# A change to a kernel

A Trainium2 kernel in raw Bass. Each change is traced through the code before it is run; then its result is given, and at the end why.

## The inputs

From the reference program:

~~~python
kernel_name = 'mk_seq_preln_d1_jaxref_r8_0cb931'
~~~

The reference program's inputs, by name, type and shape:

~~~text
L0_attn_x: float32 [4, 512, 128]
L0_attn_W_B: float32 [128, 128]
L0_attn_b_B: float32 [128]
L0_attn_W_C: float32 [128, 128]
L0_attn_b_C: float32 [128]
L0_attn_W_dt1: float32 [128, 32]
L0_attn_b_dt1: float32 [32]
L0_attn_W_dt2: float32 [32, 128]
L0_attn_b_dt2: float32 [128]
L0_attn_omega_base: float32 [128]
L0_attn_D: float32 [128]
L0_attn_W_out: float32 [128, 128]
L0_attn_b_out: float32 [128]
L0_ffn_Wr: float32 [8, 128]
L0_ffn_W1: float32 [8, 512, 128]
L0_ffn_W2: float32 [8, 128, 512]
L0_ffn_W3: float32 [8, 512, 128]
~~~

## The kernel

This version passes the check below. Parts that the changes do not touch are left out, as marked.

~~~python
from contextlib import ExitStack
import math
import numpy as np
import concourse.bass as bass
from concourse import mybir
P = 128
F32 = mybir.dt.float32
F32R = mybir.dt.float32r
BF16 = mybir.dt.bfloat16
I32 = mybir.dt.int32
U32 = mybir.dt.uint32
ALU = mybir.AluOpType
ACT = mybir.ActivationFunctionType
AX = mybir.AxisListType
BATCH, SEQ, DIM = 4, 512, 128
TOKENS = BATCH * SEQ
NT = TOKENS // P
TB = SEQ // P
EXPERTS, FF = 8, 512
NE = EXPERTS - 1
KF = FF // P
TILES = (TOKENS + NE * (P - 1)) // P
REGION = NT
TAIL = TILES - TOKENS // P
SORTED = NE * REGION + TAIL
ROW = DIM + 2
TOKENS_OFF = 2 * TOKENS
EPS = 1e-5
SET_LN_EXP, SET_SILU_SIN = 6, 18
MAGIC = 1.5 * 2.0 ** 23
ZROWS = 2
TWO_PI = 6.283185
def build(nc, x, vecs, b_dt1, rows, w_b, w_c, w_dt1t, w_dt2, w_out, w_rt, w_ff, out, scratch):
    with ExitStack() as ctx:
        def sb(name, shape, dt=F32):
            return ctx.enter_context(nc.sbuf_tensor(name, shape, dt))
        def sem(name):
            return ctx.enter_context(nc.semaphore(name))
        bank = [ctx.enter_context(nc.psum_tensor(f"bank{i}", [P, 512], F32)) for i in range(8)]
        wB, wC, wO = sb("wB", [P, DIM]), sb("wC", [P, DIM]), sb("wO", [P, DIM])
        wd1t, wd2, bd1 = sb("wd1t", [32, DIM]), sb("wd2", [32, DIM]), sb("bd1", [32, 1])
        wdt, bdt = sb("wdt", [P, DIM]), sb("bdt", [P, 1])
        wR = sb("wR", [P, EXPERTS])
        w_e0 = sb("w_e0", [P, 3 * FF])
        stage = sb("stage", [P, 2, 3 * FF])
        vec = sb("vec", [P, 4])
        turn = sb("turn", [P, 1])
        RANKS_AT = TB * EXPERTS
        half_pi = sb("half_pi", [P, 1])
        row = sb("row", [P, 2, DIM])
        ident = sb("ident", [P, P])
# ... lines 52 to 57 left out
        mv = sb("mv", [P, NT, 2])
        rstd, vpe = sb("rstd", [P, NT]), sb("vpe", [P, NT])
# ... lines 60 to 62 left out
        xnT = sb("xnT", [P, TOKENS])
        one = sb("one", [P, SEQ])
# ... lines 65 to 67 left out
        xn2S = sb("xn2S", [P, SEQ])
        pay = sb("pay", [P, NT, ROW])
        sil = sb("sil", [P, 2, FF])
        hT0 = sb("hT0", [P, KF, SEQ])
        y0T = sb("y0T", [P, SEQ])
        y0 = xnT[:].rearrange("p (j d) -> p j d", d=DIM)
# ... lines 74 to 92 left out
        SPLIT = 2 * 3 * FF
        HELD = 5
        with ExitStack() as early:
            def eb(name, shape, dt=F32):
                return early.enter_context(nc.sbuf_tensor(name, shape, dt))
            eb("held", [P, HELD * SPLIT])
            r_pos = eb("r_pos", [P, TOKENS])
            r_log = eb("r_log", [P, TOKENS])
            r_abs, cum, kph, tph = (eb(n, [P, SEQ]) for n in ("r_abs", "cum", "kph", "tph"))
            names = ("nf", "naf", "sn", "cs", "cc", "csn", "mr", "mi", "ret")
            nf, naf, sn, cs, cc, csn, mr, mi, ret = (eb(n, [P, SEQ]) for n in names)
            cont = eb("cont", [P, TOKENS])
            CmT = eb("CmT", [P, TOKENS])
        wx = sb("wx", [P, NE, 2, 3 * FF], F32R)
        xs = sb("xs", [P, 2, ROW])
        xh, xl = sb("xh", [P, 2, P], F32R), sb("xl", [P, 2, P], F32R)
        hN = sb("hN", [P, 2, FF])
        hh, hl = sb("hh", [P, 2, FF], F32R), sb("hl", [P, 2, FF], F32R)
        ys = sb("ys", [P, TILES * DIM])
        s_xb = [sem(f"s_x{b}") for b in range(BATCH)]
        s_w, s_v, s_e0, s_zero, w_hi, w_lo = (sem(n) for n in ("s_w", "s_v", "s_e0", "s_zero", "w_hi", "w_lo"))
        s_st = [sem("s_st0"), sem("s_st1")]
        c_ones, c_id, c_pool, c_dve = sem("c_ones"), sem("c_id"), sem("c_pool"), sem("c_dve")
        zeros_set, seen_set, tok_set = sem("zeros_set"), sem("seen_set"), sem("tok_set")
        wdt_mm, wdt_sb, bdt_sb = sem("wdt_mm"), sem("wdt_sb"), sem("bdt_sb")
        ln1_var, ln1_rstd, dstep = sem("ln1_var"), sem("ln1_rstd"), sem("dstep")
        xn_ready, xn_T, xnT_ready = sem("xn_ready"), sem("xn_T"), sem("xnT_ready")
        dt_mm, b_mm, c_mm = sem("dt_mm"), sem("b_mm"), sem("c_mm")
        pos_done, abs_done, exp_done, log_done = sem("pos_done"), sem("abs_done"), sem("exp_done"), sem("log_done")
        cont_done, cm_done, pstep, base_done = sem("cont_done"), sem("cm_done"), sem("pstep"), sem("base_done")
        nf_done, naf_done, sin_done, cos_done = sem("nf_done"), sem("naf_done"), sem("sin_done"), sem("cos_done")
        ret_done, y_mm, x2_done = sem("ret_done"), sem("y_mm"), sem("x2_done")
        ln2_var, ln2_rstd, xn2_done = sem("ln2_var"), sem("ln2_rstd"), sem("xn2_done")
        xn2S_ready = sem("xn2S_ready")
        xn2_T, xn2T_ready, pay_done, lg_mm = sem("xn2_T"), sem("xn2T_ready"), sem("pay_done"), sem("lg_mm")
        h_mm, sil_done, h_done, down0_mm = sem("h_mm"), sem("sil_done"), sem("h_done"), sem("down0_mm")
        y0T_ready, y0_T = sem("y0T_ready"), sem("y0_T")
# ... lines 130 to 133 left out
        base_out, s_base = sem("base_out"), sem("s_base")
# ... lines 135 to 138 left out
        def batch(t, b):
            return t[:, bass.ds(b * SEQ, SEQ)]
        def tiles(t, b):
            return t[:, bass.ds(b * TB, TB), :]
        def hold(eng):
            eng.wait_ge(c_id, 1)
        scr_tiles = scratch.rearrange("(t p) c -> t p c", p=P)
        block = ctx.enter_context(nc.Block())
        @block.sync
        def _(sp):
            for b in range(BATCH):
                sp.dma_start(xt[:, b * TB:(b + 1) * TB, :],
                             x[b * SEQ:(b + 1) * SEQ, :].rearrange("(j p) d -> p j d", p=P)).then_inc(s_xb[b], 16)
            sp.dma_start(row[:], rows.partition_broadcast(P)).then_inc(s_v, 16)
            sp.wait_ge(s_w, 16 * 8)
            sp.dma_start(w_e0[:], w_ff[:, 0:3 * FF]).then_inc(s_e0, 16)
            def load_expert(e):
                sp.dma_start(stage[:, (e - 1) % 2, :], w_ff[:, e * 3 * FF:(e + 1) * 3 * FF]).then_inc(s_st[(e - 1) % 2], 16)
            load_expert(1)
            load_expert(2)
            sp.wait_ge(zeros_set, 1)
            sp.dma_start(scratch.rearrange("(p t c) d -> p t (c d)", p=P, c=ZROWS),
                         zrow[:].rearrange("p (o c) -> p o c", o=1).to_broadcast([P, SORTED // ZROWS, ZROWS * ROW])).then_inc(s_zero, 16)
            for e in range(3, EXPERTS):
                sp.wait_ge(w_lo, e - 2)
                load_expert(e)
            def load_tile(t, q):
                place = sp.value_load(place_of[0:1, bass.ds(t, 1)], min_val=0, max_val=SORTED - 1)
                sp.dma_start(xs[:, q, :], scr_tiles[bass.ds(place, 1)].rearrange("o p c -> (o p) c")).then_inc(s_xs[q], 16)
            sp.wait_ge(places_ready, 1)
            sp.wait_ge(s_sort, 16 * NT)
            for t in range(2):
                load_tile(t, t)
            sp.wait_ge(base_out, BATCH)
            sp.dma_start(out.rearrange("(j p) d -> p j d", p=P), y0).then_inc(s_base, 16)
            with sp.Fori(1, TILES // 2) as i:
                for q in range(2):
                    t = 2 * i + q
                    sp.wait_ge(xs_T, t - 1)
                    sp.wait_ge(dgate, t - 1)
                    sp.wait_ge(dtok, t - 1)
                    load_tile(t, q)
        @block.gpsimd
        def _(pool):
# ... lines 183 to 189 left out
            pool.affine_select(out=tri[:], in_=ones_bf[:], compare_op=ALU.is_ge, fill=0.0, base=-1,
                               pattern=[[1, P]], channel_multiplier=-1).then_inc(c_pool, 1)
            pool.memset(half_pi[:], math.pi / 2).then_inc(c_pool, 1)
            pool.memset(zrow[:], 0.0).then_inc(zeros_set, 1)
            pool.wait_ge(ln1_var, 1)
            for b in range(BATCH):
                of = slice(b * TB, (b + 1) * TB)
                pool.tensor_tensor(rstd[:, of], vpe[:, of], minus_half[:, of], ALU.pow).then_inc(ln1_rstd, 1)
            pool.iota(eidx[:], pattern=[[0, TB], [1, NE]], base=0, channel_multiplier=0,
                      allow_small_or_imprecise_dtypes=True).then_inc(c_pool, 1)
            pool.iota(starts[:], pattern=[[REGION, NE]], base=0, channel_multiplier=0,
# ... lines 201 to 219 left out
            def low_parts(e):
                pool.wait_ge(w_hi, e)
                pool.tensor_tensor(wx[:, e - 1, 1, :], stage[:, (e - 1) % 2, :],
                                   wx[:, e - 1, 0, :].bitcast(F32), ALU.subtract).then_inc(w_lo, 1)
            def sort_rows(b):
                pool.wait_ge(pay_gate, b + 1)
                pool.wait_ge(pay_done, b + 1)
                pool.wait_ge(pos_ready, b + 1)
                for j in range(b * TB, (b + 1) * TB):
                    pool.indirect_dma_start(scratch, bass.IndirectOffsetOnAxis(pos_i[:, j:j + 1], 0),
                                            pay[:, j, :], None).then_inc(s_sort, 16)
            low_parts(1)
            low_parts(2)
            for b, experts in enumerate(((3,), (4,), (5,), (6, 7))):
                pool.wait_ge(ln2_var, b + 1)
                pool.tensor_tensor(rstd[:, 0:TB], vpe[:, 0:TB], minus_half[:, 0:TB], ALU.pow).then_inc(ln2_rstd, 1)
                if b == 1:
                    pool.wait_ge(tok_set, 1)
                    pool.wait_ge(s_zero, 16)
                if b:
                    sort_rows(b - 1)
                for e in experts:
                    low_parts(e)
            sort_rows(BATCH - 1)
            pool.wait_ge(s_base, 16)
            for t in range(TILES):
                pool.wait_ge(dtok, t + 1)
                pool.wait_ge(dy, t + 1)
                pool.indirect_dma_start(out, bass.IndirectOffsetOnAxis(ytok[:, t:t + 1], 0),
                                        ys[:, t * DIM:(t + 1) * DIM], None, bounds_check=TOKENS - 1,
                                        oob_is_err=False, compute_op=ALU.add).then_inc(s_out, 16)
            pool.wait_ge(s_out, 16 * TILES)
        @block.scalar
        def _(act):
            for dst, src in ((wd1t, w_dt1t), (wd2, w_dt2), (bd1, b_dt1), (vec, vecs), (wB, w_b), (wC, w_c),
                             (wO, w_out), (wR, w_rt)):
                act.dma_start(dst[:], src).then_inc(s_w, 16)
            def load_table(which):
                act.add_instruction(mybir.InstLoadActFuncSet(
                    name=nc.get_next_instruction_name(), act_func_set_id=which, ins=[], outs=[]))
            load_table(SET_LN_EXP)
            act.wait_ge(wdt_mm, 1)
            act.activation(wdt[:], bank[1][:, 0:DIM], ACT.Copy).then_inc(wdt_sb, 1)
            def keep_turned(b, q):
                hold(act)
                act.wait_ge(xn_T, b + 1)
                act.activation(batch(xnT, b), bank[4 * q][:], ACT.Copy).then_inc(xnT_ready, 1)
            def softplus_and_c(b):
                act.wait_ge(dt_mm, b + 1)
                act.wait_ge(bdt_sb, 1)
                act.activation(r_abs[:], bank[1][:], ACT.Abs, bias=bdt[:, 0:1]).then_inc(abs_done, 1)
                hold(act)
                act.wait_ge(abs_done, b + 1)
                act.activation(batch(r_log, b), r_abs[:], ACT.Exp, scale=-1.0).then_inc(exp_done, 1)
                hold(act)
                act.wait_ge(exp_done, b + 1)
                act.activation(batch(r_log, b), batch(r_log, b), ACT.Ln, bias=1.0).then_inc(log_done, 1)
                hold(act)
                act.wait_ge(c_mm, b + 1)
                act.activation(batch(CmT, b), bank[3][:], ACT.Identity, bias=vec[:, 1:2]).then_inc(cm_done, 1)
            keep_turned(0, 0)
            keep_turned(1, 1)
            softplus_and_c(0)
            keep_turned(2, 0)
            softplus_and_c(1)
            keep_turned(3, 1)
            softplus_and_c(2)
            softplus_and_c(3)
            load_table(SET_SILU_SIN)
            def phase(b, first=False):
                act.wait_ge(nf_done, b + 1)
                if not first:
                    act.wait_ge(ret_done, b)
                act.activation(naf[:], nf[:], ACT.Abs).then_inc(naf_done, 1)
                act.activation(sn[:], nf[:], ACT.Sin, scale=-TWO_PI).then_inc(sin_done, 1)
                act.wait_ge(naf_done, b + 1)
                act.activation(cs[:], naf[:], ACT.Sin, scale=-TWO_PI, bias=half_pi[:, 0:1]).then_inc(cos_done, 1)
            def high_parts(e):
                q = (e - 1) % 2
                act.wait_ge(s_st[q], 16 * ((e + 1) // 2))
                act.activation(wx[:, e - 1, 0, :], stage[:, q, :], ACT.Copy).then_inc(w_hi, 1)
# ... lines 301 to 315 left out
            def keep_y0(b):
                act.wait_ge(down0_mm, KF * (b + 1))
                if b:
                    act.wait_ge(y0_T, b)
                act.activation(y0T[:], bank[7][:], ACT.Copy).then_inc(y0T_ready, 1)
            def exponentials(b):
                load_table(SET_LN_EXP)
                act.wait_ge(z_ready, b + 1)
                act.activation(tiles(ex, b), tiles(ex, b), ACT.Exp).then_inc(rt_exp, 1)
                load_table(SET_SILU_SIN)
# ... lines 326 to 397 left out
        @block.tensor
        def _(pe):
            mm = pe.matmul
            pe.wait_ge(s_w, 16 * 8)
            mm(bank[1][:, 0:DIM], wd1t[:], wd2[:], start=True, stop=True)
            mm(bank[1][:, DIM:DIM + 1], wd2[:], bd1[:], start=True, stop=True).then_inc(wdt_mm, 1)
            pe.wait_ge(c_id, 1)
            pe.wait_ge(wdt_sb, 1)
            pe.wait_ge(bdt_sb, 1)
            def turn(b, first=False):
                pe.wait_ge(xn_ready, b + 1)
                if not first:
                    pe.wait_ge(xnT_ready, b - 1)
                for j in range(TB):
                    last = pe.transpose(bank[4 * (b % 2)][:, j * P:(j + 1) * P], xn[:, b * TB + j, :], ident[:])
                last.then_inc(xn_T, 1)
            def project(b, first=False):
                pe.wait_ge(xnT_ready, b + 1)
                if not first:
                    pe.wait_ge(abs_done, b)
                    pe.wait_ge(pos_done, b)
                mm(bank[1][:], wdt[:], batch(xnT, b), start=True, stop=True).then_inc(dt_mm, 1)
                if not first:
                    pe.wait_ge(cont_done, b)
                mm(bank[2][:], wB[:], batch(xnT, b), start=True, stop=True).then_inc(b_mm, 1)
                if not first:
                    pe.wait_ge(cm_done, b)
                mm(bank[3][:], wC[:], batch(xnT, b), start=True, stop=True).then_inc(c_mm, 1)
            for b in range(BATCH):
                turn(b, b < 2)
                if b:
                    project(b - 1, b == 1)
            project(BATCH - 1)
            def out_proj(b, first=False):
                pe.wait_ge(ret_done, b + 1)
                if not first:
                    pe.wait_ge(x2_done, b)
                for j in range(TB):
                    last = mm(bank[4][:, j * DIM:(j + 1) * DIM], ret[:, j * P:(j + 1) * P], wO[:], start=True, stop=True)
                last.then_inc(y_mm, 1)
            def turn2(b, first=False):
                pe.wait_ge(xn2_done, b + 1)
                if not first:
                    pe.wait_ge(xn2S_ready, b)
                for j in range(TB):
                    last = pe.transpose(bank[5][:, j * P:(j + 1) * P], xn2[:, j, :], ident[:])
                last.then_inc(xn2_T, 1)
            def logits(b, first=False):
                pe.wait_ge(xn2S_ready, b + 1)
                if not first:
                    pe.wait_ge(z_ready, b)
                    pe.wait_ge(rank_read, b)
                for j in range(TB):
                    last = mm(bank[6][:, j * EXPERTS:(j + 1) * EXPERTS], xn2S[:, j * P:(j + 1) * P], wR[:], start=True, stop=True)
                last.then_inc(lg_mm, 1)
            def hidden0(b, k):
                if b or k >= 2:
                    pe.wait_ge(h_done, KF * b + k - 1)
                pair = 2 * (k % 2)
                mm(bank[pair][:], w_e0[:, k * P:(k + 1) * P], batch(xn2T, b), start=True, stop=True)
                mm(bank[pair + 1][:], w_e0[:, FF + k * P:FF + (k + 1) * P], batch(xn2T, b), start=True, stop=True).then_inc(h_mm, 1)
            def down0(b, k):
                pe.wait_ge(h_done, KF * b + k + 1)
                if b and k == 0:
                    pe.wait_ge(base_out, b)
                mm(bank[7][:], w_e0[:, 2 * FF + k * DIM:2 * FF + (k + 1) * DIM], hT0[:, k, :],
                   start=(k == 0), stop=(k == KF - 1)).then_inc(down0_mm, 1)
            def turn_y0(b):
                pe.wait_ge(y0T_ready, b + 1)
                for j in range(TB):
                    last = pe.transpose(bank[7][:, j * P:(j + 1) * P], y0T[:, j * P:(j + 1) * P], ident[:])
                last.then_inc(y0_T, 1)
            def ranks(b):
                pe.wait_ge(oh_done, b + 1)
                pe.wait_ge(z_ready, b + 1)
                if b:
                    pe.wait_ge(seen_done, b)
                else:
                    pe.wait_ge(seen_set, 1)
                at = RANKS_AT
                past = seen[:].rearrange("p (o e) -> p o e", o=1).to_broadcast([P, TB, NE])
                mm(bank[6][:, at:at + TB * NE], tri[:], tiles(oh, b), start=True, stop=False)
                mm(bank[6][:, at:at + TB * NE], ones_bf[:], past, start=False, stop=False)
                for j in range(TB - 1):
                    after = oh[:, b * TB + j:b * TB + j + 1, :].to_broadcast([P, TB - 1 - j, NE])
                    last = mm(bank[6][:, at + (j + 1) * NE:at + TB * NE], ones_bf[:], after, start=False, stop=(j == TB - 2))
                if b == BATCH - 1:
                    at += TB * NE
                    mm(bank[6][:, at:at + NE], ones_bf[:], seen[:], start=True, stop=False)
                    for j in range(TB):
                        last = mm(bank[6][:, at:at + NE], ones_bf[:], oh[:, b * TB + j, :], start=False, stop=(j == TB - 1))
                last.then_inc(rank_mm, 1)
            out_proj(0, True)
            turn2(0, True)
            logits(0, True)
            pe.wait_ge(s_e0, 16)
            pe.wait_ge(pos_done, BATCH)
            pe.wait_ge(cont_done, BATCH)
            pe.wait_ge(cm_done, BATCH)
            for b in range(1, BATCH):
                out_proj(b)
                if b >= 2:
# ... lines 500 to 504 left out
                down0(b - 1, 0)
                hidden0(b - 1, 2)
                logits(b)
                down0(b - 1, 1)
                hidden0(b - 1, 3)
                down0(b - 1, 2)
                down0(b - 1, 3)
# ... lines 512 to 525 left out
            PARTS = ((0, 0), (1, 0), (0, 1))
            def weights(e, part, at, n):
                return wx[:, bass.ds(e, 1), part, at:at + n].rearrange("p o n -> p (o n)")
            def up(bk, m, e, t, q):
                for n, (low, part) in enumerate(PARTS):
                    last = mm(bank[bk][:], (xh, xl)[low][:, q, :], weights(e, part, m * FF, FF), start=(n == 0), stop=(n == 2))
                return last
            def expert(t):
                return pe.value_load(expert_of[0:1, bass.ds(t, 1)], min_val=0, max_val=NE - 1)
# ... lines 535 to 586 left out
        def _(dve):
            count = [0]
            def link(ins):
                count[0] += 1
                ins.then_inc(dstep, 1)
                dve.wait_ge(dstep, count[0])
            def statistics(n):
                for j in range(n):
                    last = dve.bn_aggr(mv[:, j, :], st[:, j, :])
                link(last)
                return dve.tensor_scalar(vpe[:, 0:n], mv[:, 0:n, 1:2].rearrange("p n o -> p (n o)"), EPS, None, ALU.add)
            for b in range(BATCH):
                dve.wait_ge(s_xb[b], 16)
                for j in range(b * TB, (b + 1) * TB):
                    last = dve.bn_stats(st[:, j:j + 1, :], xt[:, j:j + 1, :])
            link(last)
            statistics(NT).then_inc(ln1_var, 1)
            dve.wait_ge(wdt_sb, 1)
            dve.tensor_tensor(bdt[:], bank[1][:, DIM:DIM + 1], vec[:, 2:3], ALU.add).then_inc(bdt_sb, 1)
            dve.tensor_scalar(turn[:], vec[:, 3:4], 1.0 / (2.0 * math.pi), None, ALU.mult).then_inc(c_dve, 1)
            def normalise(b):
                dve.wait_ge(ln1_rstd, b + 1)
                for j in range(b * TB, (b + 1) * TB):
                    last = dve.tensor_scalar(xn[:, j, :], xt[:, j, :], mv[:, j, 0:1], rstd[:, j:j + 1],
                                             ALU.subtract, ALU.mult)
                last.then_inc(xn_ready, 1)
            def contents(b):
                dve.wait_ge(abs_done, b + 1)
                dve.tensor_scalar(batch(r_pos, b), bank[1][:], bdt[:, 0:1], 0.0, ALU.add, ALU.max).then_inc(pos_done, 1)
                dve.wait_ge(b_mm, b + 1)
                dve.scalar_tensor_tensor(out=batch(cont, b), in0=bank[2][:], scalar=vec[:, 0:1], in1=batch(xnT, b),
                                         op0=ALU.add, op1=ALU.mult).then_inc(cont_done, 1)
            for b in range(BATCH):
                normalise(b)
            def phases(b):
                dve.wait_ge(log_done, b + 1)
                link(dve.tensor_tensor_scan(cum[:], batch(r_pos, b), batch(r_log, b), 0.0, ALU.add, ALU.add))
                dve.tensor_scalar(tph[:], cum[:], turn[:, 0:1], None, ALU.mult)
                link(dve.tensor_scalar(kph[:], cum[:], turn[:, 0:1], MAGIC, ALU.mult, ALU.add))
                if b:
                    dve.wait_ge(sin_done, b)
                    dve.wait_ge(naf_done, b)
                dve.scalar_tensor_tensor(out=nf[:], in0=kph[:], scalar=MAGIC, in1=tph[:],
                                         op0=ALU.subtract, op1=ALU.subtract).then_inc(nf_done, 1)
            def memory_sin(b):
                dve.wait_ge(sin_done, b + 1)
                link(dve.tensor_tensor(csn[:], batch(cont, b), sn[:], ALU.mult))
                link(dve.tensor_tensor_scan(mi[:], one[:], csn[:], 0.0, ALU.mult, ALU.add))
            def memory_cos(b):
                dve.wait_ge(cos_done, b + 1)
                link(dve.tensor_tensor(cc[:], batch(cont, b), cs[:], ALU.mult))
                link(dve.tensor_tensor_scan(mr[:], one[:], cc[:], 0.0, ALU.mult, ALU.add))
            def retrieve(b):
                link(dve.tensor_tensor(csn[:], mi[:], sn[:], ALU.mult))
                link(dve.tensor_tensor(cc[:], mr[:], cs[:], ALU.mult))
                link(dve.tensor_tensor(mr[:], cc[:], csn[:], ALU.add))
                dve.wait_ge(cm_done, b + 1)
                if b:
                    dve.wait_ge(y_mm, b)
                dve.tensor_tensor(ret[:], mr[:], batch(CmT, b), ALU.mult).then_inc(ret_done, 1)
            def residual(b):
                dve.wait_ge(y_mm, b + 1)
                dve.wait_ge(base_done, b + 1)
                dve.tensor_tensor(tiles(x2, b), bank[4][:].rearrange("p (j d) -> p j d", j=TB), tiles(xt, b),
                                  ALU.add).then_inc(x2_done, 1)
                dve.wait_ge(x2_done, b + 1)
                for j in range(TB):
                    last = dve.bn_stats(st[:, j:j + 1, :], x2[:, b * TB + j:b * TB + j + 1, :])
                link(last)
                statistics(TB).then_inc(ln2_var, 1)
            def normalise2(b):
                dve.wait_ge(ln2_rstd, b + 1)
                if b:
                    dve.wait_ge(xn2_T, b)
                    dve.wait_ge(pay_done, b)
                for j in range(TB):
                    last = dve.tensor_scalar(xn2[:, j, :], x2[:, b * TB + j, :], mv[:, j, 0:1], rstd[:, j:j + 1],
                                             ALU.subtract, ALU.mult)
                last.then_inc(xn2_done, 1)
            def over(t, n):
                return t[:].rearrange("p (j o) -> p j o", o=1).to_broadcast([P, TB, n])
# ... lines 668 to 686 left out
            def count_seen(b):
                link(dve.tensor_reduce(seen_b[:], tiles(oh, b).rearrange("p j e -> p e j"), AX.X, ALU.add))
                dve.tensor_tensor(seen[:], seen[:], seen_b[:], ALU.add).then_inc(seen_done, 1)
# ... lines 690 to 704 left out
            def hidden0(b, k):
                dve.wait_ge(sil_done, KF * b + k + 1)
                if b:
                    dve.wait_ge(down0_mm, KF * (b - 1) + k + 1)
                dve.tensor_tensor(hT0[:, k, :], sil[:, k % 2, :], bank[2 * (k % 2) + 1][:], ALU.mult).then_inc(h_done, 1)
            def add_expert0(b):
                dve.wait_ge(y0_T, b + 1)
                for j in range(TB):
                    last = dve.scalar_tensor_tensor(out=y0[:, b * TB + j, :], in0=bank[7][:, j * P:(j + 1) * P],
                                                    scalar=g0[:, b * TB + j:b * TB + j + 1], in1=x2[:, b * TB + j, :],
                                                    op0=ALU.mult, op1=ALU.add)
                last.then_inc(base_out, 1)
            dve.wait_ge(c_dve, 1)
            dve.wait_ge(c_ones, 4)
            contents(0)
            contents(1)
            phases(0)
            contents(2)
            contents(3)
            memory_sin(0)
# ... lines 725 to 778 left out
            def token(t, q, i):
                dve.wait_ge(s_xs[q], 16 * (i + 1))
                dve.tensor_scalar(ytok[:, bass.ds(t, 1)], xs[:, q, DIM + 1:DIM + 2], float(TOKENS_OFF), None,
                                  ALU.add).then_inc(dtok, 1)
# ... lines 783 to 821 left out
_OUT = (BATCH, SEQ, DIM)
def kernel(**a):
    import concourse.bacc as _bacc
    from concourse.bass_utils import run_bass_kernel_spmd as _run
    def col(v):
        return np.ascontiguousarray(np.asarray(v).reshape(-1, 1))
    w1, w2, w3 = (np.asarray(a["L0_ffn_" + n]) for n in ("W1", "W2", "W3"))
    put = {
        "x": np.asarray(a["L0_attn_x"]).reshape(TOKENS, DIM),
        "vecs": np.concatenate([col(a["L0_attn_" + n]) for n in ("b_B", "b_C", "b_dt2", "omega_base")], axis=1),
        "b_dt1": col(a["L0_attn_b_dt1"]),
        "rows": np.stack([np.asarray(a["L0_attn_D"]), np.asarray(a["L0_attn_b_out"])]),
        "w_b": np.asarray(a["L0_attn_W_B"]),
        "w_c": np.asarray(a["L0_attn_W_C"]),
        "w_dt1t": np.asarray(a["L0_attn_W_dt1"]).T,
        "w_dt2": np.asarray(a["L0_attn_W_dt2"]),
        "w_out": np.asarray(a["L0_attn_W_out"]),
        "w_rt": np.asarray(a["L0_ffn_Wr"]).T,
        "w_ff": np.stack([w1.transpose(2, 0, 1), w3.transpose(2, 0, 1),
                          w2.reshape(EXPERTS, DIM, KF, P).transpose(3, 0, 2, 1).reshape(P, EXPERTS, FF)],
                         axis=2).reshape(P, EXPERTS * 3 * FF),
# ... lines 843 to 845 left out
    for name, v in put.items():
        v = np.ascontiguousarray(v)
        arrays[name + "_in"] = v
        args.append(nc.dram_tensor(name + "_in", v.shape, mybir.dt.from_np(v.dtype), kind="ExternalInput").ap())
    out = nc.dram_tensor("out_0", [TOKENS, DIM], F32, kind="ExternalOutput").ap()
    scratch = nc.dram_tensor("sorted_rows", [SORTED * P, ROW], F32, kind="Internal").ap()
# ... lines 852 to 855 left out
~~~

## The check

Each version is built for the chip and then run in the instruction-level simulator with its race detector on. The run must end, and the outputs must be finite and agree with the reference within bounds. A version can fail by a data race, a semaphore race, a deadlock, NaN or inf, wrong values, a read of memory that it has not written, or a refusal by the build. The simulator fills memory that was never written with NaN and refuses most reads of bytes that still belong to an earlier tile.

## Change 1, to the kernel above

~~~diff
--- before.py
+++ after.py
@@ -12,7 +12,7 @@
 ALU = mybir.AluOpType
 ACT = mybir.ActivationFunctionType
 AX = mybir.AxisListType
-BATCH, SEQ, DIM = 4, 512, 128
+BATCH, SEQ, DIM, DT_RANK = 4, 512, 128, 32
 TOKENS = BATCH * SEQ
 NT = TOKENS // P
 TB = SEQ // P
@@ -30,20 +30,22 @@
 MAGIC = 1.5 * 2.0 ** 23
 ZROWS = 2
 TWO_PI = 6.283185
-def build(nc, x, vecs, b_dt1, rows, w_b, w_c, w_dt1t, w_dt2, w_out, w_rt, w_ff, out, scratch):
+def build(nc, x, rows, w_dt, w_att, w_ff, out, scratch):
     with ExitStack() as ctx:
         def sb(name, shape, dt=F32):
             return ctx.enter_context(nc.sbuf_tensor(name, shape, dt))
         def sem(name):
             return ctx.enter_context(nc.semaphore(name))
         bank = [ctx.enter_context(nc.psum_tensor(f"bank{i}", [P, 512], F32)) for i in range(8)]
-        wB, wC, wO = sb("wB", [P, DIM]), sb("wC", [P, DIM]), sb("wO", [P, DIM])
-        wd1t, wd2, bd1 = sb("wd1t", [32, DIM]), sb("wd2", [32, DIM]), sb("bd1", [32, 1])
+        wd = sb("wd", [DT_RANK, 2 * DIM + 1])
+        wd1t, wd2, bd1 = wd[:, 0:DIM], wd[:, DIM:2 * DIM], wd[:, 2 * DIM:2 * DIM + 1]
         wdt, bdt = sb("wdt", [P, DIM]), sb("bdt", [P, 1])
-        wR = sb("wR", [P, EXPERTS])
+        wa = sb("wa", [P, 3 * DIM + EXPERTS + 4])
+        wB, wC, wO = (wa[:, n * DIM:(n + 1) * DIM] for n in range(3))
+        wR = wa[:, 3 * DIM:3 * DIM + EXPERTS]
+        vec = wa[:, 3 * DIM + EXPERTS:]
         w_e0 = sb("w_e0", [P, 3 * FF])
         stage = sb("stage", [P, 2, 3 * FF])
-        vec = sb("vec", [P, 4])
         turn = sb("turn", [P, 1])
         RANKS_AT = TB * EXPERTS
         half_pi = sb("half_pi", [P, 1])
@@ -99,10 +101,9 @@
             r_pos = eb("r_pos", [P, TOKENS])
             r_log = eb("r_log", [P, TOKENS])
             r_abs, cum, kph, tph = (eb(n, [P, SEQ]) for n in ("r_abs", "cum", "kph", "tph"))
-            names = ("nf", "naf", "sn", "cs", "cc", "csn", "mr", "mi", "ret")
-            nf, naf, sn, cs, cc, csn, mr, mi, ret = (eb(n, [P, SEQ]) for n in names)
+            names = ("nf", "naf", "sn", "cs", "cc", "csn", "mr", "mi", "mis", "ret")
+            nf, naf, sn, cs, cc, csn, mr, mi, mis, ret = (eb(n, [P, SEQ]) for n in names)
             cont = eb("cont", [P, TOKENS])
-            CmT = eb("CmT", [P, TOKENS])
         wx = sb("wx", [P, NE, 2, 3 * FF], F32R)
         xs = sb("xs", [P, 2, ROW])
         xh, xl = sb("xh", [P, 2, P], F32R), sb("xl", [P, 2, P], F32R)
@@ -110,7 +111,7 @@
         hh, hl = sb("hh", [P, 2, FF], F32R), sb("hl", [P, 2, FF], F32R)
         ys = sb("ys", [P, TILES * DIM])
         s_xb = [sem(f"s_x{b}") for b in range(BATCH)]
-        s_w, s_v, s_e0, s_zero, w_hi, w_lo = (sem(n) for n in ("s_w", "s_v", "s_e0", "s_zero", "w_hi", "w_lo"))
+        s_w, s_wd, s_v, s_e0, s_zero, w_hi, w_lo = (sem(n) for n in ("s_w", "s_wd", "s_v", "s_e0", "s_zero", "w_hi", "w_lo"))
         s_st = [sem("s_st0"), sem("s_st1")]
         c_ones, c_id, c_pool, c_dve = sem("c_ones"), sem("c_id"), sem("c_pool"), sem("c_dve")
         zeros_set, seen_set, tok_set = sem("zeros_set"), sem("seen_set"), sem("tok_set")
@@ -119,7 +120,8 @@
         xn_ready, xn_T, xnT_ready = sem("xn_ready"), sem("xn_T"), sem("xnT_ready")
         dt_mm, b_mm, c_mm = sem("dt_mm"), sem("b_mm"), sem("c_mm")
         pos_done, abs_done, exp_done, log_done = sem("pos_done"), sem("abs_done"), sem("exp_done"), sem("log_done")
-        cont_done, cm_done, pstep, base_done = sem("cont_done"), sem("cm_done"), sem("pstep"), sem("base_done")
+        cont_done, pstep, base_done = sem("cont_done"), sem("pstep"), sem("base_done")
+        csn_done, cc_done, mi_done, mis_done = sem("csn_done"), sem("cc_done"), sem("mi_done"), sem("mis_done")
         nf_done, naf_done, sin_done, cos_done = sem("nf_done"), sem("naf_done"), sem("sin_done"), sem("cos_done")
         ret_done, y_mm, x2_done = sem("ret_done"), sem("y_mm"), sem("x2_done")
         ln2_var, ln2_rstd, xn2_done = sem("ln2_var"), sem("ln2_rstd"), sem("xn2_done")
@@ -143,6 +145,7 @@
         def hold(eng):
             eng.wait_ge(c_id, 1)
         scr_tiles = scratch.rearrange("(t p) c -> t p c", p=P)
+        DT_BANK, B_BANK, DOWN0_BANK = (1, 2, 3, 5), (6, 7, 1, 2), (7, 7, 7, 4)
         block = ctx.enter_context(nc.Block())
         @block.sync
         def _(sp):
@@ -150,7 +153,7 @@
                 sp.dma_start(xt[:, b * TB:(b + 1) * TB, :],
                              x[b * SEQ:(b + 1) * SEQ, :].rearrange("(j p) d -> p j d", p=P)).then_inc(s_xb[b], 16)
             sp.dma_start(row[:], rows.partition_broadcast(P)).then_inc(s_v, 16)
-            sp.wait_ge(s_w, 16 * 8)
+            sp.wait_ge(s_w, 16)
             sp.dma_start(w_e0[:], w_ff[:, 0:3 * FF]).then_inc(s_e0, 16)
             def load_expert(e):
                 sp.dma_start(stage[:, (e - 1) % 2, :], w_ff[:, e * 3 * FF:(e + 1) * 3 * FF]).then_inc(s_st[(e - 1) % 2], 16)
@@ -191,9 +194,9 @@
                                pattern=[[1, P]], channel_multiplier=-1).then_inc(c_pool, 1)
             pool.memset(half_pi[:], math.pi / 2).then_inc(c_pool, 1)
             pool.memset(zrow[:], 0.0).then_inc(zeros_set, 1)
-            pool.wait_ge(ln1_var, 1)
             for b in range(BATCH):
                 of = slice(b * TB, (b + 1) * TB)
+                pool.wait_ge(ln1_var, b + 1)
                 pool.tensor_tensor(rstd[:, of], vpe[:, of], minus_half[:, of], ALU.pow).then_inc(ln1_rstd, 1)
             pool.iota(eidx[:], pattern=[[0, TB], [1, NE]], base=0, channel_multiplier=0,
                       allow_small_or_imprecise_dtypes=True).then_inc(c_pool, 1)
@@ -228,14 +231,33 @@
                 for j in range(b * TB, (b + 1) * TB):
                     pool.indirect_dma_start(scratch, bass.IndirectOffsetOnAxis(pos_i[:, j:j + 1], 0),
                                             pay[:, j, :], None).then_inc(s_sort, 16)
+            def turned_contents(b):
+                pool.wait_ge(cont_done, b + 1)
+                pool.wait_ge(sin_done, b + 1)
+                if b:
+                    pool.wait_ge(mi_done, b)
+                    pool.wait_ge(ret_done, b)
+                pool.tensor_tensor(csn[:], batch(cont, b), sn[:], ALU.mult).then_inc(csn_done, 1)
+                pool.wait_ge(cos_done, b + 1)
+                pool.tensor_tensor(cc[:], batch(cont, b), cs[:], ALU.mult).then_inc(cc_done, 1)
+            def retrieved_sin(b):
+                pool.wait_ge(mi_done, b + 1)
+                pool.tensor_tensor(mis[:], mi[:], sn[:], ALU.mult).then_inc(mis_done, 1)
+            turned_contents(0)
+            retrieved_sin(0)
             low_parts(1)
-            low_parts(2)
-            for b, experts in enumerate(((3,), (4,), (5,), (6, 7))):
+            turned_contents(1)
+            for b, experts in enumerate(((2, 3), (4,), (5,), (6, 7))):
                 pool.wait_ge(ln2_var, b + 1)
                 pool.tensor_tensor(rstd[:, 0:TB], vpe[:, 0:TB], minus_half[:, 0:TB], ALU.pow).then_inc(ln2_rstd, 1)
                 if b == 1:
                     pool.wait_ge(tok_set, 1)
                     pool.wait_ge(s_zero, 16)
+                if b == 0:
+                    retrieved_sin(1)
+                elif b + 1 < BATCH:
+                    turned_contents(b + 1)
+                    retrieved_sin(b + 1)
                 if b:
                     sort_rows(b - 1)
                 for e in experts:
@@ -251,40 +273,33 @@
             pool.wait_ge(s_out, 16 * TILES)
         @block.scalar
         def _(act):
-            for dst, src in ((wd1t, w_dt1t), (wd2, w_dt2), (bd1, b_dt1), (vec, vecs), (wB, w_b), (wC, w_c),
-                             (wO, w_out), (wR, w_rt)):
-                act.dma_start(dst[:], src).then_inc(s_w, 16)
+            act.dma_start(wd[:], w_dt).then_inc(s_wd, 16)
+            act.dma_start(wa[:], w_att).then_inc(s_w, 16)
             def load_table(which):
                 act.add_instruction(mybir.InstLoadActFuncSet(
                     name=nc.get_next_instruction_name(), act_func_set_id=which, ins=[], outs=[]))
             load_table(SET_LN_EXP)
             act.wait_ge(wdt_mm, 1)
-            act.activation(wdt[:], bank[1][:, 0:DIM], ACT.Copy).then_inc(wdt_sb, 1)
-            def keep_turned(b, q):
-                hold(act)
+            act.activation(wdt[:], bank[6][:, 0:DIM], ACT.Copy).then_inc(wdt_sb, 1)
+            def keep_turned(b):
                 act.wait_ge(xn_T, b + 1)
-                act.activation(batch(xnT, b), bank[4 * q][:], ACT.Copy).then_inc(xnT_ready, 1)
-            def softplus_and_c(b):
+                act.activation(batch(xnT, b), bank[4 * (b % 2)][:], ACT.Copy).then_inc(xnT_ready, 1)
+            def softplus(b):
                 act.wait_ge(dt_mm, b + 1)
                 act.wait_ge(bdt_sb, 1)
-                act.activation(r_abs[:], bank[1][:], ACT.Abs, bias=bdt[:, 0:1]).then_inc(abs_done, 1)
-                hold(act)
+                act.activation(r_abs[:], bank[DT_BANK[b]][:], ACT.Abs, bias=bdt[:, 0:1]).then_inc(abs_done, 1)
                 act.wait_ge(abs_done, b + 1)
                 act.activation(batch(r_log, b), r_abs[:], ACT.Exp, scale=-1.0).then_inc(exp_done, 1)
-                hold(act)
                 act.wait_ge(exp_done, b + 1)
                 act.activation(batch(r_log, b), batch(r_log, b), ACT.Ln, bias=1.0).then_inc(log_done, 1)
-                hold(act)
-                act.wait_ge(c_mm, b + 1)
-                act.activation(batch(CmT, b), bank[3][:], ACT.Identity, bias=vec[:, 1:2]).then_inc(cm_done, 1)
-            keep_turned(0, 0)
-            keep_turned(1, 1)
-            softplus_and_c(0)
-            keep_turned(2, 0)
-            softplus_and_c(1)
-            keep_turned(3, 1)
-            softplus_and_c(2)
-            softplus_and_c(3)
+            keep_turned(0)
+            keep_turned(1)
+            softplus(0)
+            keep_turned(2)
+            softplus(1)
+            keep_turned(3)
+            softplus(2)
+            softplus(3)
             load_table(SET_SILU_SIN)
             def phase(b, first=False):
                 act.wait_ge(nf_done, b + 1)
@@ -317,7 +332,7 @@
                 act.wait_ge(down0_mm, KF * (b + 1))
                 if b:
                     act.wait_ge(y0_T, b)
-                act.activation(y0T[:], bank[7][:], ACT.Copy).then_inc(y0T_ready, 1)
+                act.activation(y0T[:], bank[DOWN0_BANK[b]][:], ACT.Copy).then_inc(y0T_ready, 1)
             def exponentials(b):
                 load_table(SET_LN_EXP)
                 act.wait_ge(z_ready, b + 1)
@@ -398,47 +413,55 @@
         @block.tensor
         def _(pe):
             mm = pe.matmul
-            pe.wait_ge(s_w, 16 * 8)
-            mm(bank[1][:, 0:DIM], wd1t[:], wd2[:], start=True, stop=True)
-            mm(bank[1][:, DIM:DIM + 1], wd2[:], bd1[:], start=True, stop=True).then_inc(wdt_mm, 1)
+            pe.wait_ge(s_wd, 16)
+            mm(bank[6][:, 0:DIM], wd1t, wd2, start=True, stop=True)
+            mm(bank[6][:, DIM:DIM + 1], wd2, bd1, start=True, stop=True).then_inc(wdt_mm, 1)
             pe.wait_ge(c_id, 1)
-            pe.wait_ge(wdt_sb, 1)
-            pe.wait_ge(bdt_sb, 1)
-            def turn(b, first=False):
+            def turn(b):
                 pe.wait_ge(xn_ready, b + 1)
-                if not first:
+                if b >= 2:
                     pe.wait_ge(xnT_ready, b - 1)
                 for j in range(TB):
                     last = pe.transpose(bank[4 * (b % 2)][:, j * P:(j + 1) * P], xn[:, b * TB + j, :], ident[:])
                 last.then_inc(xn_T, 1)
-            def project(b, first=False):
+            def project_dt(b):
                 pe.wait_ge(xnT_ready, b + 1)
-                if not first:
-                    pe.wait_ge(abs_done, b)
-                    pe.wait_ge(pos_done, b)
-                mm(bank[1][:], wdt[:], batch(xnT, b), start=True, stop=True).then_inc(dt_mm, 1)
-                if not first:
-                    pe.wait_ge(cont_done, b)
-                mm(bank[2][:], wB[:], batch(xnT, b), start=True, stop=True).then_inc(b_mm, 1)
-                if not first:
-                    pe.wait_ge(cm_done, b)
-                mm(bank[3][:], wC[:], batch(xnT, b), start=True, stop=True).then_inc(c_mm, 1)
-            for b in range(BATCH):
-                turn(b, b < 2)
-                if b:
-                    project(b - 1, b == 1)
-            project(BATCH - 1)
+                mm(bank[DT_BANK[b]][:], wdt[:], batch(xnT, b), start=True, stop=True).then_inc(dt_mm, 1)
+            def project_b(b):
+                pe.wait_ge(s_w, 16)
+                if b >= 2:
+                    pe.wait_ge(abs_done, b - 1)
+                    pe.wait_ge(pos_done, b - 1)
+                mm(bank[B_BANK[b]][:], wB, batch(xnT, b), start=True, stop=True).then_inc(b_mm, 1)
+            def project_c(b):
+                mm(bank[5][:], wC, batch(xnT, b), start=True, stop=True).then_inc(c_mm, 1)
+            turn(0)
+            turn(1)
+            pe.wait_ge(wdt_sb, 1)
+            pe.wait_ge(bdt_sb, 1)
+            project_dt(0)
+            turn(2)
+            project_dt(1)
+            project_b(0)
+            turn(3)
+            project_dt(2)
+            project_b(1)
+            project_dt(3)
+            project_b(2)
+            project_b(3)
+            pe.wait_ge(abs_done, BATCH)
+            pe.wait_ge(pos_done, BATCH)
+            project_c(0)
             def out_proj(b, first=False):
                 pe.wait_ge(ret_done, b + 1)
                 if not first:
                     pe.wait_ge(x2_done, b)
                 for j in range(TB):
-                    last = mm(bank[4][:, j * DIM:(j + 1) * DIM], ret[:, j * P:(j + 1) * P], wO[:], start=True, stop=True)
+                    last = mm(bank[4][:, j * DIM:(j + 1) * DIM], ret[:, j * P:(j + 1) * P], wO, start=True, stop=True)
                 last.then_inc(y_mm, 1)
             def turn2(b, first=False):
                 pe.wait_ge(xn2_done, b + 1)
-                if not first:
-                    pe.wait_ge(xn2S_ready, b)
+                pe.wait_ge(ret_done, b + 1)
                 for j in range(TB):
                     last = pe.transpose(bank[5][:, j * P:(j + 1) * P], xn2[:, j, :], ident[:])
                 last.then_inc(xn2_T, 1)
@@ -448,7 +471,7 @@
                     pe.wait_ge(z_ready, b)
                     pe.wait_ge(rank_read, b)
                 for j in range(TB):
-                    last = mm(bank[6][:, j * EXPERTS:(j + 1) * EXPERTS], xn2S[:, j * P:(j + 1) * P], wR[:], start=True, stop=True)
+                    last = mm(bank[6][:, j * EXPERTS:(j + 1) * EXPERTS], xn2S[:, j * P:(j + 1) * P], wR, start=True, stop=True)
                 last.then_inc(lg_mm, 1)
             def hidden0(b, k):
                 if b or k >= 2:
@@ -458,14 +481,17 @@
                 mm(bank[pair + 1][:], w_e0[:, FF + k * P:FF + (k + 1) * P], batch(xn2T, b), start=True, stop=True).then_inc(h_mm, 1)
             def down0(b, k):
                 pe.wait_ge(h_done, KF * b + k + 1)
-                if b and k == 0:
-                    pe.wait_ge(base_out, b)
-                mm(bank[7][:], w_e0[:, 2 * FF + k * DIM:2 * FF + (k + 1) * DIM], hT0[:, k, :],
+                if k == 0:
+                    if b == BATCH - 1:
+                        pe.wait_ge(x2_done, BATCH)
+                    elif b:
+                        pe.wait_ge(base_out, b)
+                mm(bank[DOWN0_BANK[b]][:], w_e0[:, 2 * FF + k * DIM:2 * FF + (k + 1) * DIM], hT0[:, k, :],
                    start=(k == 0), stop=(k == KF - 1)).then_inc(down0_mm, 1)
             def turn_y0(b):
                 pe.wait_ge(y0T_ready, b + 1)
                 for j in range(TB):
-                    last = pe.transpose(bank[7][:, j * P:(j + 1) * P], y0T[:, j * P:(j + 1) * P], ident[:])
+                    last = pe.transpose(bank[DOWN0_BANK[b]][:, j * P:(j + 1) * P], y0T[:, j * P:(j + 1) * P], ident[:])
                 last.then_inc(y0_T, 1)
             def ranks(b):
                 pe.wait_ge(oh_done, b + 1)
@@ -490,10 +516,9 @@
             out_proj(0, True)
             turn2(0, True)
             logits(0, True)
+            project_c(1)
             pe.wait_ge(s_e0, 16)
-            pe.wait_ge(pos_done, BATCH)
             pe.wait_ge(cont_done, BATCH)
-            pe.wait_ge(cm_done, BATCH)
             for b in range(1, BATCH):
                 out_proj(b)
                 if b >= 2:
@@ -505,6 +530,8 @@
                 down0(b - 1, 0)
                 hidden0(b - 1, 2)
                 logits(b)
+                if b + 1 < BATCH:
+                    project_c(b + 1)
                 down0(b - 1, 1)
                 hidden0(b - 1, 3)
                 down0(b - 1, 2)
@@ -590,36 +617,46 @@
                 count[0] += 1
                 ins.then_inc(dstep, 1)
                 dve.wait_ge(dstep, count[0])
-            def statistics(n):
-                for j in range(n):
+            def statistics(of):
+                for j in range(of.start, of.stop):
                     last = dve.bn_aggr(mv[:, j, :], st[:, j, :])
                 link(last)
-                return dve.tensor_scalar(vpe[:, 0:n], mv[:, 0:n, 1:2].rearrange("p n o -> p (n o)"), EPS, None, ALU.add)
-            for b in range(BATCH):
+                return dve.tensor_scalar(vpe[:, of], mv[:, of, 1:2].rearrange("p n o -> p (n o)"), EPS, None, ALU.add)
+            def statistics1(b):
                 dve.wait_ge(s_xb[b], 16)
+                of = slice(b * TB, (b + 1) * TB)
                 for j in range(b * TB, (b + 1) * TB):
                     last = dve.bn_stats(st[:, j:j + 1, :], xt[:, j:j + 1, :])
-            link(last)
-            statistics(NT).then_inc(ln1_var, 1)
-            dve.wait_ge(wdt_sb, 1)
-            dve.tensor_tensor(bdt[:], bank[1][:, DIM:DIM + 1], vec[:, 2:3], ALU.add).then_inc(bdt_sb, 1)
-            dve.tensor_scalar(turn[:], vec[:, 3:4], 1.0 / (2.0 * math.pi), None, ALU.mult).then_inc(c_dve, 1)
+                link(last)
+                statistics(of).then_inc(ln1_var, 1)
             def normalise(b):
                 dve.wait_ge(ln1_rstd, b + 1)
                 for j in range(b * TB, (b + 1) * TB):
                     last = dve.tensor_scalar(xn[:, j, :], xt[:, j, :], mv[:, j, 0:1], rstd[:, j:j + 1],
                                              ALU.subtract, ALU.mult)
                 last.then_inc(xn_ready, 1)
+            def positive(b):
+                dve.wait_ge(abs_done, b + 1)
+                dve.tensor_scalar(batch(r_pos, b), bank[DT_BANK[b]][:], bdt[:, 0:1], 0.0, ALU.add, ALU.max).then_inc(pos_done, 1)
             def contents(b):
-                dve.wait_ge(abs_done, b + 1)
-                dve.tensor_scalar(batch(r_pos, b), bank[1][:], bdt[:, 0:1], 0.0, ALU.add, ALU.max).then_inc(pos_done, 1)
                 dve.wait_ge(b_mm, b + 1)
-                dve.scalar_tensor_tensor(out=batch(cont, b), in0=bank[2][:], scalar=vec[:, 0:1], in1=batch(xnT, b),
+                dve.scalar_tensor_tensor(out=batch(cont, b), in0=bank[B_BANK[b]][:], scalar=vec[:, 0:1], in1=batch(xnT, b),
                                          op0=ALU.add, op1=ALU.mult).then_inc(cont_done, 1)
-            for b in range(BATCH):
-                normalise(b)
+            statistics1(0)
+            statistics1(1)
+            normalise(0)
+            statistics1(2)
+            normalise(1)
+            dve.wait_ge(wdt_sb, 1)
+            dve.wait_ge(s_w, 16)
+            dve.tensor_tensor(bdt[:], bank[6][:, DIM:DIM + 1], vec[:, 2:3], ALU.add).then_inc(bdt_sb, 1)
+            dve.tensor_scalar(turn[:], vec[:, 3:4], 1.0 / (2.0 * math.pi), None, ALU.mult).then_inc(c_dve, 1)
+            statistics1(3)
+            normalise(2)
+            normalise(3)
             def phases(b):
                 dve.wait_ge(log_done, b + 1)
+                dve.wait_ge(pos_done, b + 1)
                 link(dve.tensor_tensor_scan(cum[:], batch(r_pos, b), batch(r_log, b), 0.0, ALU.add, ALU.add))
                 dve.tensor_scalar(tph[:], cum[:], turn[:, 0:1], None, ALU.mult)
                 link(dve.tensor_scalar(kph[:], cum[:], turn[:, 0:1], MAGIC, ALU.mult, ALU.add))
@@ -629,21 +666,22 @@
                 dve.scalar_tensor_tensor(out=nf[:], in0=kph[:], scalar=MAGIC, in1=tph[:],
                                          op0=ALU.subtract, op1=ALU.subtract).then_inc(nf_done, 1)
             def memory_sin(b):
-                dve.wait_ge(sin_done, b + 1)
-                link(dve.tensor_tensor(csn[:], batch(cont, b), sn[:], ALU.mult))
-                link(dve.tensor_tensor_scan(mi[:], one[:], csn[:], 0.0, ALU.mult, ALU.add))
+                dve.wait_ge(csn_done, b + 1)
+                if b:
+                    dve.wait_ge(mis_done, b)
+                dve.tensor_tensor_scan(mi[:], one[:], csn[:], 0.0, ALU.mult, ALU.add).then_inc(mi_done, 1)
             def memory_cos(b):
-                dve.wait_ge(cos_done, b + 1)
-                link(dve.tensor_tensor(cc[:], batch(cont, b), cs[:], ALU.mult))
+                dve.wait_ge(cc_done, b + 1)
                 link(dve.tensor_tensor_scan(mr[:], one[:], cc[:], 0.0, ALU.mult, ALU.add))
             def retrieve(b):
-                link(dve.tensor_tensor(csn[:], mi[:], sn[:], ALU.mult))
                 link(dve.tensor_tensor(cc[:], mr[:], cs[:], ALU.mult))
-                link(dve.tensor_tensor(mr[:], cc[:], csn[:], ALU.add))
-                dve.wait_ge(cm_done, b + 1)
+                dve.wait_ge(mis_done, b + 1)
+                link(dve.tensor_tensor(mr[:], cc[:], mis[:], ALU.add))
+                dve.wait_ge(c_mm, b + 1)
                 if b:
                     dve.wait_ge(y_mm, b)
-                dve.tensor_tensor(ret[:], mr[:], batch(CmT, b), ALU.mult).then_inc(ret_done, 1)
+                dve.scalar_tensor_tensor(out=ret[:], in0=bank[5][:], scalar=vec[:, 1:2], in1=mr[:],
+                                         op0=ALU.add, op1=ALU.mult).then_inc(ret_done, 1)
             def residual(b):
                 dve.wait_ge(y_mm, b + 1)
                 dve.wait_ge(base_done, b + 1)
@@ -653,7 +691,7 @@
                 for j in range(TB):
                     last = dve.bn_stats(st[:, j:j + 1, :], x2[:, b * TB + j:b * TB + j + 1, :])
                 link(last)
-                statistics(TB).then_inc(ln2_var, 1)
+                statistics(slice(0, TB)).then_inc(ln2_var, 1)
             def normalise2(b):
                 dve.wait_ge(ln2_rstd, b + 1)
                 if b:
@@ -710,15 +748,19 @@
             def add_expert0(b):
                 dve.wait_ge(y0_T, b + 1)
                 for j in range(TB):
-                    last = dve.scalar_tensor_tensor(out=y0[:, b * TB + j, :], in0=bank[7][:, j * P:(j + 1) * P],
+                    last = dve.scalar_tensor_tensor(out=y0[:, b * TB + j, :], in0=bank[DOWN0_BANK[b]][:, j * P:(j + 1) * P],
                                                     scalar=g0[:, b * TB + j:b * TB + j + 1], in1=x2[:, b * TB + j, :],
                                                     op0=ALU.mult, op1=ALU.add)
                 last.then_inc(base_out, 1)
             dve.wait_ge(c_dve, 1)
             dve.wait_ge(c_ones, 4)
+            positive(0)
+            phases(0)
+            positive(1)
             contents(0)
+            positive(2)
             contents(1)
-            phases(0)
+            positive(3)
             contents(2)
             contents(3)
             memory_sin(0)
@@ -828,15 +870,12 @@
     w1, w2, w3 = (np.asarray(a["L0_ffn_" + n]) for n in ("W1", "W2", "W3"))
     put = {
         "x": np.asarray(a["L0_attn_x"]).reshape(TOKENS, DIM),
-        "vecs": np.concatenate([col(a["L0_attn_" + n]) for n in ("b_B", "b_C", "b_dt2", "omega_base")], axis=1),
-        "b_dt1": col(a["L0_attn_b_dt1"]),
         "rows": np.stack([np.asarray(a["L0_attn_D"]), np.asarray(a["L0_attn_b_out"])]),
-        "w_b": np.asarray(a["L0_attn_W_B"]),
-        "w_c": np.asarray(a["L0_attn_W_C"]),
-        "w_dt1t": np.asarray(a["L0_attn_W_dt1"]).T,
-        "w_dt2": np.asarray(a["L0_attn_W_dt2"]),
-        "w_out": np.asarray(a["L0_attn_W_out"]),
-        "w_rt": np.asarray(a["L0_ffn_Wr"]).T,
+        "w_dt": np.concatenate([np.asarray(a["L0_attn_W_dt1"]).T, np.asarray(a["L0_attn_W_dt2"]),
+                                col(a["L0_attn_b_dt1"])], axis=1),
+        "w_att": np.concatenate([np.asarray(a["L0_attn_" + n]) for n in ("W_B", "W_C", "W_out")]
+                                + [np.asarray(a["L0_ffn_Wr"]).T]
+                                + [col(a["L0_attn_" + n]) for n in ("b_B", "b_C", "b_dt2", "omega_base")], axis=1),
         "w_ff": np.stack([w1.transpose(2, 0, 1), w3.transpose(2, 0, 1),
                           w2.reshape(EXPERTS, DIM, KF, P).transpose(3, 0, 2, 1).reshape(P, EXPERTS, FF)],
                          axis=2).reshape(P, EXPERTS * 3 * FF),
~~~

### Trace

1. The hunks, in diff order.
- Constants and signature: DT_RANK added; `build` takes x, rows, w_dt, w_att, w_ff.
- Weights: `wd` [32, 257] and `wa` [128, 396] replace nine tensors; the old names become slices.
- Early buffers: `mis` added, `CmT` removed.
- Semaphores: s_wd, csn_done, cc_done, mi_done, mis_done added; cm_done removed.
- Bank tables: DT_BANK (1,2,3,5), B_BANK (6,7,1,2), DOWN0_BANK (7,7,7,4).
- sync: s_w count 16.
- gpsimd: ln1_var per batch, `turned_contents`, `retrieved_sin`, low_parts(2) moved.
- scalar: two DMAs, wdt from bank 6, holds gone, C copy gone.
- tensor: projections split and reordered; `project_c` into bank 5; turn2 and down0 waits changed.
- vector: statistics per batch, `positive` split off, memory and retrieve products moved, C read from PSUM.
- host: packed arrays.

2. Packing. `wd` columns are 128 + 128 + 1 = 257, matching W_dt1.T, W_dt2, b_dt1. `wa` columns are 3*128 + 8 + 4 = 396, in the order W_B, W_C, W_out, Wr.T, then b_B, b_C, b_dt2, omega. The `vec` columns 0..3 keep their meaning. The `put` order is x, rows, w_dt, w_att, w_ff, as in the signature. PE reads `wd` after s_wd 16 and `wa` after s_w 16; DVE waits s_w 16 before `vec`. Each name is written before use.

3. Bank 6 start. PE writes columns 0..128; ACT reads 0..127 after wdt_mm 1; DVE reads column 128 after `wdt_sb` 1, so the two readers never meet. `project_b(0)` overwrites bank 6 only after PE passed wdt_sb and bdt_sb. Closed.

4. LayerNorm 1. statistics1(b) writes vpe for slice b, ln1_var reaches b+1, Pool waits `ln1_var, b + 1`, and DVE waits ln1_rstd b+1. The bn_aggr to vpe read is linked. DVE order stat0, stat1, norm0, stat2, norm1, bdt, stat3, norm2, norm3 needs only wdt_sb from ACT, which needs wdt_mm from PE. No cycle.

5. Projection banks by hand. dt: banks 1, 2, 3, 5. B(0) goes to 6, B(1) to 7, B(2) to bank 1 after abs_done 1 and pos_done 1, B(3) to bank 2 after abs_done 2 and pos_done 2. ACT's Abs and DVE's `positive(b)` on one bank are separated by abs_done. project_c(0) into bank 5 waits abs_done 4 and pos_done 4, closing DT_BANK[3]. Turns 2 and 3 reuse banks 0 and 4 after xnT_ready 1 and 2.

6. Can this stage block? positive(0) needs dt_mm 1, issued after turn(1). phases(0) needs log_done 1 and pos_done 1. positive(1) needs ACT past keep_turned(2), whose xn_T 3 comes before project_dt(1). contents(0) needs b_mm 1. positive(2) needs keep_turned(3); turn(3) follows project_b(0), which waits only s_w. contents(1) needs b_mm 2, issued before project_b(2)'s wait. positive(3) needs dt_mm 4, also before that wait, and PE's own pos_done 1 is met early. It drains.

7. Removed holds: `hold` waited on c_id 1, a value already met once PE passed it to reach xn_T. On ACT, r_abs is written, then abs_done, read by Exp, then exp_done waited before Ln; the next Abs is after that. r_log in place is ordered by exp_done. Closed.

8. Rotation buffers, b = 0, 1, 3. csn(b) is written after mi_done b, the previous scan's completion. cc(b) is written after ret_done b, past DVE's last read of cc. DVE scans wait csn_done and cc_done b+1. mi(b) waits mis_done b, so Pool has read the old mi. mis(b) is written after mi_done b+1, which follows retrieve(b-1)'s linked read on DVE. ACT rewrites sn and cs only after ret_done b, which follows mis_done b and both products. For b = 3 the same values 3 and 4 hold. mr is rewritten after cc_done b+1, itself behind ret_done b.

9. The C operand. `retrieve` takes one PSUM tensor, bank 5, and SBUF mr, legal since the Trainium skill allows VectorE at most one PSUM tensor input. It waits c_mm b+1. turn2(b) then overwrites bank 5 after ret_done b+1. project_c(b+1) follows logits(b), which waits `xn2S_ready` b+1. Whether some other reader of bank 5 (keep_norm) finishes later than xn2S_ready is left out. The old turn2 relied on that same count, a hint only, as left-out waits could have stood before it.

10. Late read of xnT: y0 aliases xnT, and add_expert0(b) writes batch b's 512 columns. Does project_c(b) still need them? c_mm b+1 precedes ret_done b+1, x2, and base_out b+1, and project_c(b+1) reads other columns. Closed.

11. Banks of the later stage. hidden0 uses banks 0..3 and down0(0) bank 7 after cont_done 4, with pos_done 4 passed earlier. logits(0) in bank 6 is behind ret_done 1, which needs csn_done 1 and so cont_done 1. out_proj(0) in bank 4 is behind xnT_ready 4. down0(3,0) in bank 4 waits x2_done 4; keep_y0, turn_y0 and add_expert0 all index DOWN0_BANK[3] = 4 and chain by y0T_ready 4 and y0_T 4. Whether the expert stage's first use of bank 4 waits for base_out 4 is left out.

12. Does the later schedule block? Pool's low_parts(1) needs w_hi 1 before turned_contents(1). retrieved_sin(1) stands behind ln2_var 1, and turned_contents(2) behind ln2_var 2. So DVE must run residual(0) before retrieve(1), and residual(1) before memory_sin(2). retrieve(1) also needs c_mm 2, hence logits(0) and normalise2(0) first. The DVE and ACT call orders are left out. PE's printed order, turn2(0) and logits(0) before out_proj(1), is consistent with that order but does not prove it.

13. Overlay. wx is 86016 bytes: 61440 in `held`, 24576 over r_pos, r_log and the four 2048-byte buffers, exactly as before. xs through ys take 26640 bytes over the ten 2048-byte buffers and `cont` (28672). mis occupies bytes 16384..18432 there, under ys, written only in the tile stage. load_tile waits s_sort 16*16, after every batch is sorted, and so after retrieve(3). Space shrinks by 8192 - 2048 bytes in the early group.

14. Weight staging: load_expert(3) waits w_lo 1 and load_expert(4) w_lo 2, now behind retrieved_sin(1). low_parts still runs 1..7 in order, so counts stay right, and no printed wait returns to it.

15. Weighing. No printed line shows a fault. The riskiest new access is project_c(b) sharing bank 5 with turn2; ret_done b+1 and xn2S_ready close it both ways. What remains is the left-out order (a deadlock) and bank 4 in the expert prologue (a race). The forecast is a pass.

Verdict before the run: it passes the check (chance of passing: 75 in 100).

### Result

The version passed the check.

## Why change 1 passed

A near version failed with a data race:

~~~text
RaceCondition: Single-core race (core 0)
READ(r_pos) without proper synchronization with prior op WRITE(r_pos) which is DVE instruction #55, but this READ is only synchronized with DVE instructions through #46.
Prior Instruction I-1915 : DVE TensorScalarPtr wait:S[abs_done]>=1 out=[dt.float32@r_pos_set:[[2048, 128], [1, 512]]] in=[dt.float32@bank1_set:[[512, 128], [1, 512]], dt.float32@bdt_set:[[1, 128], [1, 1]], 0] op0=AluOpType.add reverse0=False op1=AluOpType.max reverse1=False apply_transpose=False is_tensor_scalar_addr=False is_scalar_tensor_tensor=False is_tensor_tensor_scan=False negate_second_output=False  update:S[pos_done]++1
[cut]
~~~

From that version to this one:

~~~diff
--- before.py
+++ after.py
@@ -657,4 +657,5 @@
             def phases(b):
                 dve.wait_ge(log_done, b + 1)
+                dve.wait_ge(pos_done, b + 1)
                 link(dve.tensor_tensor_scan(cum[:], batch(r_pos, b), batch(r_log, b), 0.0, ALU.add, ALU.add))
                 dve.tensor_scalar(tph[:], cum[:], turn[:, 0:1], None, ALU.mult)
~~~

The easiest place to break is the new order `positive(0)` then `phases(0)` on DVE. `positive(0)` writes `r_pos` and increments `pos_done`; the next compute instruction is the scan that reads `r_pos`. `dve.wait_ge(log_done, b + 1)` does not order the two. `log_done` comes from ACT's Abs, Exp and Ln chain, which waits for `abs_done` and `exp_done` but never for `pos_done`. The line that closes it is `dve.wait_ge(pos_done, b + 1)` in `phases`.

The near version lacks only that line. Its message names the write, DVE instruction #55, a TensorScalarPtr that waits `S[abs_done]>=1`, reads bank1 and updates `pos_done`. The READ(r_pos) was synchronized only through #46. The reader is not printed, but the first `r_pos` read is likely the scan in `phases(0)`.

The deciding rule is in the message and in the Trainium skill's VectorE page: program order and the DRAIN do not make a same-engine read after write safe.

In the earlier kernel `contents(1)` came before `phases(0)`. It waited for `abs_done` 2, which needs `dt_mm` 2, and PE issued that matmul only after `pe.wait_ge(pos_done, b)` with b = 1. The change removed both that order and that wait. The near version on a chip: not run.

The trace in hindsight. The pass was foreseen, but step 15 named bank 5 as the riskiest access. The deciding read is in step 6, which says "phases(0) needs log_done 1 and pos_done 1" only while looking for a deadlock; it never says that this wait orders the `r_pos` write before the scan.

Step 1 is false in "replaces nine tensors": `wB`, `wC`, `wO`, `wd1t`, `wd2`, `bd1`, `wR` and `vec` are eight.

Steps 9, 11 and 12 left points on unprinted lines: other readers of bank 5, the expert stage's first use of bank 4, and the DVE and ACT call orders. The simulator pass reports no race or deadlock there; the chip was not run.

To carry over. When a reorder puts a VectorE write directly before a VectorE read of the same buffer, check that a wait that covers the write, or an explicit drain, stands before the read. Also trace whether a removed wait on another engine used to carry that order.
